# A change to a kernel

A Trainium2 kernel in Tile for eight cores. Each change is traced through the code before it is run; then its result is given, and at the end why.

## The inputs

From the reference program:

~~~python
kernel_name = 'mk_seq_postln_d1_jaxref_r8_9094c1'
~~~

The reference program's inputs, by name, type and shape, before any split over the cores:

~~~text
L0_attn_x: bfloat16 [2, 512, 512]
L0_attn_in_proj_w: bfloat16 [18560, 512]
L0_attn_conv_w: bfloat16 [10240, 1, 4]
L0_attn_conv_b: bfloat16 [10240]
L0_attn_dt_bias: bfloat16 [128]
L0_attn_A_log: bfloat16 [128]
L0_attn_D: bfloat16 [128]
L0_attn_norm_w: bfloat16 [8192]
L0_attn_out_proj_w: bfloat16 [512, 8192]
L0_ffn_lora_A: bfloat16 [8, 16, 512]
L0_ffn_lora_B: bfloat16 [8, 512, 16]
L0_ffn_W: bfloat16 [512, 512]
L0_ffn_bias: bfloat16 [512]
L0_ffn_lora_weights: bfloat16 [8]
~~~

## The kernel

This version passes the check below.

~~~python
import numpy as np
import concourse.bass as bass
import concourse.tile as tile
from concourse import mybir
BF = mybir.dt.bfloat16
F32 = mybir.dt.float32
ALU = mybir.AluOpType
ACT = mybir.ActivationFunctionType
GROUPS = [list(range(8))]
SH = ("core_a", "core_b", "hbm")
NH = 16
CH = 1024
NE = 8
K1 = 7
K2 = 14
NP = 14
def input_shard_spec():
    return {
        "L0_attn_dt_bias": (SH,),
        "L0_attn_A_log": (SH,),
        "L0_attn_D": (SH,),
        "L0_attn_norm_w": (SH,),
        "L0_attn_out_proj_w": (None, SH),
    }
def _consts():
    k = np.arange(128)
    tri = (k[:, None] <= k[None, :]).astype(np.float32)
    ident = np.eye(128, dtype=np.float32)
    t = (k % 32) // 4
    j = k % 4
    isl = t < 3
    iss = (t >= 3) & (t < 6)
    isn = t >= 6
    m = np.zeros((128, 16), np.float32)
    m[:, 0] = -np.isin(t, [1, 2, 4, 5, 7]).astype(np.float32)
    m[:, 1] = -np.isin(t, [2, 5]).astype(np.float32)
    for jj in range(4):
        m[:, 2 + jj] = isl * (j == jj)
        m[:, 6 + jj] = (~isl) * (j == jj)
    m[:, 10] = -1.0 * iss + 1.0 * isn
    m[:, 11] = 1.0 * isl
    i32 = np.zeros((128, 32), np.float32)
    i32[k, k % 32] = 1.0
    kk = k % 32
    sp = np.arange(32)
    ml = np.where(((kk[:, None] < 31) & (kk[:, None] < sp[None, :])) | (kk[:, None] == 31), -1e30, 0.0).astype(np.float32)
    mr = np.zeros((128, 224), np.float32)
    mr[:, 0:96] = (kk == 31)[:, None]
    mr[:, 96:128] = (kk[:, None] == sp[None, :]) & (kk < 31)[:, None]
    f = np.concatenate([tri, ident, m], axis=1)
    b = np.concatenate([ident, i32, ml, mr], axis=1).astype(mybir.dt.np(BF))
    return f, b
def kernel(tc, ins, outs):
    nc = tc.nc
    out = outs[0]
    x = ins["L0_attn_x"]
    w_in = ins["L0_attn_in_proj_w"]
    conv_w = ins["L0_attn_conv_w"]
    conv_b = ins["L0_attn_conv_b"]
    cf, cb = _consts()
    cdram = nc.inline_tensor(cf, name="ssd_consts")
    bdram = nc.inline_tensor(cb, name="ssd_consts_b")
    from contextlib import ExitStack
    with ExitStack() as es:
        cp = es.enter_context(tc.sbuf_pool(name="persist", bufs=1))
        wk = es.enter_context(tc.sbuf_pool(name="work", bufs=2))
        ps = es.enter_context(tc.psum_pool(name="ps", bufs=8))
        dr = es.enter_context(tc.tile_pool(name="dram", bufs=1, space=bass.MemoryType.DRAM))
        def bank(dt=F32, cols=512, p=128):
            return ps.tile([p, cols], dt, name="bk", tag="bk")
        def k1(shape, dt, name):
            return wk.tile(shape, dt, name=name, tag="k1", bufs=K1)
        def k2(shape, dt, name):
            return wk.tile(shape, dt, name=name, tag="k2", bufs=K2)
        es.enter_context(
            tc.manual_schedule(
                engines={mybir.EngineType.PE, mybir.EngineType.Activation, mybir.EngineType.DVE, mybir.EngineType.Pool}
            )
        )
        xT = cp.tile([128, 4, 1024], BF, name="xT")
        xf = x[:, :, :].flatten_outer_dims()
        def tload(o, i, eng=None):
            (eng or nc.sync).dma_start_transpose(out=o, in_=i)
        cst = cp.tile([128, 272], F32, name="cst")
        cstb = cp.tile([128, 416], BF, name="cstb")
        nc.scalar.preload_act_table_set("natural_log_exp_and_others")
        nc.scalar.dma_start(out=cstb[:], in_=bdram[:, :])
        tload(xT[:, :, 0:512], xf[0:512, :])
        pid = nc.partition_id()
        wdtT = cp.tile([128, 4, 16], BF, name="wdtT")
        whP = cp.tile([128, 4, 2, 4, 4, 32], BF, name="whP")
        wgT = cp.tile([128, 4, 1024], BF, name="wgT")
        wbT = cp.tile([128, 4, 128], BF, name="wbT")
        wcT = cp.tile([128, 4, 128], BF, name="wcT")
        wfT = cp.tile([128, 4, 512], BF, name="wfT")
        whN = cp.tile([128, 8, 512], BF, name="whN", tag="wT")
        for c in range(4):
            nc.scalar.dma_start(
                out=whN[:, 2 * c:2 * c + 2, :], in_=w_in[bass.ds(pid * 1024 + (8192 + 256 * c), 256), :].rearrange("(b p) c -> p b c", p=128)
            )
        tload(wdtT[:], w_in[bass.ds(pid * 16 + 18432, 16), :])
        tload(xT[:, :, 512:1024], xf[512:1024, :])
        tload(wbT[:], w_in[bass.ds(pid * 128 + 16384, 128), :])
        tload(wcT[:, :, 0:96], w_in[bass.ds(pid * 128 + (17408 + 32), 96), :])
        tload(wcT[:, :, 96:128], w_in[bass.ds(pid * 128 + 17408, 32), :])
        for c in range(4):
            tload(wgT[:, :, 256 * c:256 * c + 256], w_in[bass.ds(pid * 1024 + (256 * c), 256), :])
        tri = cst[:, 0:128]
        ident = cst[:, 128:256]
        msk = cst[:, 256:272]
        identb = cstb[:, 0:128]
        i32b = cstb[:, 128:160]
        mskb = cstb[:, 160:416]
        def whperm(g, dve=(1, 3)):
            for kt in range(4):
                pt = bank(BF, 512)
                for i in range(4):
                    nc.tensor.transpose(pt[:, 128 * i:128 * i + 128], whN[:, 4 * g + i, 128 * kt:128 * kt + 128], identb)
                src = pt[:].rearrange("p (i j r) -> p j i r", i=4, j=4)
                if kt not in dve:
                    nc.scalar.copy(whP[:, kt, g], src)
                else:
                    nc.vector.tensor_copy(whP[:, kt, g], src)
        hb = cp.tile([128, 32], BF, name="hb")
        nc.gpsimd.dma_start(out=hb[:, 0:16], in_=ins["L0_attn_dt_bias"][:].partition_broadcast(128))
        nc.gpsimd.dma_start(out=hb[:, 16:32], in_=ins["L0_attn_A_log"][:].partition_broadcast(128))
        nc.gpsimd.dma_start(out=cst[:], in_=cdram[:, :])
        sm = cp.tile([128, 66], BF, name="sm")
        CB, DD, NW, WP, CBB, WB = 0, 8, 16, 24, 56, 58
        for i in range(4):
            for g in range(2):
                nc.gpsimd.dma_start(
                    out=sm[32 * i:32 * i + 32, WP + 16 * g:WP + 16 * g + 16].rearrange("r (j k) -> r j k", k=4),
                    in_=conv_w[bass.ds(pid * 1024 + (512 * g + 128 * i), 128), 0, :].rearrange("(j r) k -> r j k", r=32),
                )
        for q, base in enumerate((8192, 9216)):
            nc.gpsimd.dma_start(out=sm[:, CBB + q:CBB + q + 1], in_=conv_b[bass.ds(pid * 128 + base, 128)].unsqueeze(1), allow_slow_non_contiguous=True)
            sp = 32 * q
            nc.gpsimd.dma_start(out=sm[0:128 - sp, WB + 4 * q:WB + 4 * q + 4], in_=conv_w[bass.ds(pid * 128 + (base + sp), 128 - sp), 0, :])
            if sp:
                nc.gpsimd.dma_start(out=sm[128 - sp:128, WB + 4 * q:WB + 4 * q + 4], in_=conv_w[bass.ds(pid * 128 + base, sp), 0, :])
        nc.gpsimd.dma_start(out=sm[:, CB:CB + 8], in_=conv_b[bass.ds(pid * 1024, 1024)].rearrange("(b p) -> p b", p=128), allow_slow_non_contiguous=True)
        for h in range(2):
            nc.gpsimd.dma_start(
                out=sm[64 * h:64 * h + 64, DD:DD + 8],
                in_=ins["L0_attn_D"][:].rearrange("(b t) -> t b", t=2)[h, :].partition_broadcast(64),
                allow_slow_non_contiguous=True,
            )
        nc.gpsimd.dma_start(out=sm[:, NW:NW + 8], in_=ins["L0_attn_norm_w"][:].rearrange("(b p) -> p b", p=128), allow_slow_non_contiguous=True)
        preR = cp.tile([128, NP, 516], BF, name="preR")
        onesb = cp.tile([128, 128], BF, name="onesb")
        nc.vector.memset(onesb[:], 1.0)
        nc.vector.memset(preR[:, :, 0:4], 0.0)
        def warm(n):
            pw_ = bank()
            for _ in range(n):
                nc.tensor.matmul(pw_[:].rearrange("p (a l) -> p a l", l=128), onesb[:], onesb[:].unsqueeze(1).to_broadcast([128, 4, 128]), start=True, stop=True)
        warm(9)
        epsT = cp.tile([128, 1], F32, name="epsT")
        nc.vector.memset(epsT[:], 1e-5)
        onesf = cp.tile([128, 128], F32, name="onesf")
        nc.vector.memset(onesf[:], 1.0)
        strict = cp.tile([128, 128], F32, name="strict")
        expA = cp.tile([128, 16], F32, name="expA")
        nc.scalar.activation(expA[:], hb[:, 16:32], ACT.Exp)
        smf = cp.tile([128, 66], F32, name="smf")
        dgw = cp.tile([128, 32, 32], BF, name="dgw")
        dgb = cp.tile([128, 8, 32], BF, name="dgb")
        def conv_consts():
            nc.gpsimd.tensor_copy(smf[:], sm[:])
            nc.gpsimd.tensor_tensor(
                out=dgw[:],
                in0=i32b.unsqueeze(1).to_broadcast([128, 32, 32]),
                in1=sm[:, WP:WP + 32].unsqueeze(2).to_broadcast([128, 32, 32]),
                op=ALU.mult,
            )
            nc.gpsimd.tensor_tensor(
                out=dgb[:],
                in0=i32b.unsqueeze(1).to_broadcast([128, 8, 32]),
                in1=sm[:, WB:WB + 8].unsqueeze(2).to_broadcast([128, 8, 32]),
                op=ALU.mult,
            )
        xcm = cp.tile([128, 8, 1024], BF, name="xcm")
        xtm = cp.tile([128, 2, 4, 1024], BF, name="xtm")
        sg = cp.tile([128, 8, 1024], BF, name="sg")
        bcm = cp.tile([128, 1024], BF, name="bcm")
        ccm = cp.tile([128, 1024], BF, name="ccm")
        btm = cp.tile([128, 2, 4, 128], BF, name="btm")
        dram_eA = [dr.tile([4, 16, 128], BF, name=f"eAd{b}") for b in range(2)]
        st = {}
        def dt_a(b):
            s = st[b] = dict(E={})
            pd = bank()
            for z in range(4):
                for kt in range(4):
                    nc.tensor.matmul(
                        pd[:, 16 * z:16 * z + 16], xT[:, kt, 512 * b + 128 * z:512 * b + 128 * z + 128], wdtT[:, kt, :], start=kt == 0, stop=kt == 3
                    )
            arep = k2([128, 16, 8, 4], F32, "arep")
            lrep = k2([128, 16, 8, 4], F32, "lrep")
            nc.vector.memset(arep[:, :, 6:8, :], 0.0)
            nc.vector.memset(lrep[:, :, 0:6, :], 0.0)
            r = wk.tile([128, 4, 16], F32, name="r", bufs=1)
            nc.vector.tensor_tensor(
                out=r[:], in0=pd[:, 0:64].rearrange("p (z h) -> p z h", h=16), in1=hb[:, 0:16].unsqueeze(1).to_broadcast([128, 4, 16]), op=ALU.add
            )
            na = wk.tile([128, 4, 16], F32, name="na", bufs=1)
            nc.vector.scalar_tensor_tensor(out=na[:], in0=r[:], scalar=-1.0, in1=r[:], op0=ALU.mult, op1=ALU.min)
            nc.scalar.activation(na[:], na[:], ACT.Exp)
            nc.scalar.activation(na[:], na[:], ACT.Ln, bias=1.0)
            dt = cp.tile([128, 4, 16], F32, name=f"dt{b}")
            nc.vector.scalar_tensor_tensor(out=dt[:], in0=r[:], scalar=0.0, in1=na[:], op0=ALU.max, op1=ALU.add)
            nc.vector.tensor_scalar(out=dt[:], in0=dt[:], scalar1=100.0, scalar2=0.0, op0=ALU.min, op1=ALU.max)
            ln = wk.tile([128, 4, 16], F32, name="ln", bufs=1)
            nc.vector.tensor_scalar(out=ln[:], in0=dt[:], scalar1=1e-18, scalar2=None, op0=ALU.max)
            nc.scalar.activation(ln[:], ln[:], ACT.Ln)
            dtA = wk.tile([128, 4, 16], F32, name="dtA", bufs=1)
            nc.vector.scalar_tensor_tensor(
                out=dtA[:], in0=dt[:], scalar=-1.0, in1=expA[:].unsqueeze(1).to_broadcast([128, 4, 16]), op0=ALU.mult, op1=ALU.mult
            )
            nc.vector.tensor_copy(arep[:, :, 0:6, :], dtA[:].rearrange("p z (q j) -> p (z q) j", j=4).unsqueeze(2).to_broadcast([128, 16, 6, 4]))
            nc.vector.tensor_copy(lrep[:, :, 6:8, :], ln[:].rearrange("p z (q j) -> p (z q) j", j=4).unsqueeze(2).to_broadcast([128, 16, 2, 4]))
            s.update(dt=dt, dtA=dtA, arep=arep, lrep=lrep)
        def dt_b1(b):
            s = st[b]
            pv = bank()
            af = s["arep"][:].rearrange("p a t j -> p (a t j)")
            lf = s["lrep"][:].rearrange("p a t j -> p (a t j)")
            for z in range(4):
                nc.tensor.matmul(pv[:, 128 * z:128 * z + 128], af[:, 128 * z:128 * z + 128], tri, start=True, stop=False)
                nc.tensor.matmul(pv[:, 128 * z:128 * z + 128], lf[:, 128 * z:128 * z + 128], ident, start=False, stop=True)
            hi = k1([128, 512], BF, "hi")
            nc.scalar.copy(hi[:], pv[:])
            s["hi"] = hi
            pw = bank()
            dtAf = s["dtA"][:].rearrange("p z h -> p (z h)")
            nc.tensor.matmul(pw[:, 0:64], strict[:], dtAf, start=True, stop=True)
            nc.tensor.matmul(pw[:, 64:128], onesf[:], dtAf, start=True, stop=True)
            ear = k1([128, 512], BF, "ear")
            nc.scalar.activation(ear[:], pv[:], ACT.Exp)
            for q in range(4):
                nc.sync.dma_start(
                    out=dram_eA[b][:, 4 * q:4 * q + 4, :].rearrange("z h l -> h z l"), in_=ear[32 * q:32 * q + 4, :].rearrange("h (z l) -> h z l", l=128)
                )
            ew = wk.tile([128, 128], F32, name="ew", bufs=1)
            nc.scalar.activation(ew[:], pw[:, 0:128], ACT.Exp)
            s.update(pv=pv, ew=ew)
        def dt_b2(b):
            s = st[b]
            pv, ew = s["pv"], s["ew"]
            hi = s["hi"]
            r1 = k2([128, 512], F32, "r1")
            nc.vector.scalar_tensor_tensor(out=r1[:], in0=hi[:], scalar=msk[:, 0:1], in1=pv[:], op0=ALU.mult, op1=ALU.add)
            mid = k1([128, 512], BF, "mid")
            nc.vector.tensor_copy(mid[:], r1[:])
            val = k1([128, 512], BF, "val")
            nc.vector.scalar_tensor_tensor(out=val[:], in0=mid[:], scalar=msk[:, 1:2], in1=r1[:], op0=ALU.mult, op1=ALU.add)
            s1 = k1([128, 512], BF, "s1")
            nc.vector.tensor_scalar(out=s1[:], in0=val[:], scalar1=msk[:, 10:11], scalar2=msk[:, 11:12], op0=ALU.mult, op1=ALU.add)
            mv = wk.tile([128, 4, 4, 128], BF, name=f"mv{b}", tag="eab")
            for jj in range(4):
                nc.vector.tensor_scalar(
                    out=mv[:, :, jj, :], in0=val[:].rearrange("p (z l) -> p z l", l=128),
                    scalar1=msk[:, 2 + jj:3 + jj], scalar2=msk[:, 6 + jj:7 + jj], op0=ALU.mult, op1=ALU.add,
                )
            w = cp.tile([128, 4, 16], BF, name=f"w{b}")
            nc.vector.tensor_tensor(out=w[:], in0=ew[:, 0:64].rearrange("p (z h) -> p z h", h=16), in1=s["dt"][:], op=ALU.mult)
            dcy = cp.tile([128, 4, 16], F32, name=f"dcy{b}")
            nc.vector.tensor_copy(dcy[:], ew[:, 64:128].rearrange("p (z h) -> p z h", h=16))
            s.update(w=w, dcy=dcy, mv=mv, s1=s1)
        def decay(b, z):
            s = st[b]
            e = wk.tile([128, 16, 128], BF, name="e", bufs=NE)
            bks = [bank() for _ in range(4)]
            for i in range(4):
                for q in range(4):
                    nc.tensor.matmul(
                        bks[q][32 * i:32 * i + 32, :].rearrange("p (h l) -> p h l", l=128),
                        mskb[32 * q:32 * q + 32, 0:32],
                        mskb[32 * q:32 * q + 32, 128 - 32 * i:256 - 32 * i].unsqueeze(1).to_broadcast([32, 4, 128]),
                        start=True, stop=False, tile_position=(32 * q, 32 * i), skip_group_check=True,
                    )
            for q in range(4):
                rr = slice(32 * q, 32 * q + 32)
                nc.tensor.matmul(bks[q][:], s["s1"][rr, 128 * z:128 * z + 128], s["mv"][rr, z].rearrange("p j l -> p (j l)"), start=False, stop=True, tile_position=(32 * q, 0), skip_group_check=True)
            for q in range(4):
                nc.scalar.activation(e[:, 4 * q:4 * q + 4, :], bks[q][:].rearrange("p (h l) -> p h l", l=128), ACT.Exp)
            s["E"][z] = e
        slot = [0]
        pres = {}
        def proj(key, lhs, b, act=False):
            p_ = bank()
            for kt in range(4):
                nc.tensor.matmul(p_[:], lhs(kt), xT[:, kt, 512 * b:512 * b + 512], start=kt == 0, stop=kt == 3)
            k = slot[0] % NP
            slot[0] += 1
            if act:
                nc.scalar.copy(preR[:, k, 4:516], p_[:])
            else:
                nc.vector.tensor_copy(preR[:, k, 4:516], p_[:])
            pres[key] = k
        def proj_x(b, g, j, act=False):
            proj((b, g, j), lambda kt: whP[:, kt, g, j].rearrange("p i r -> p (i r)"), b, act)
        def proj_bc(b, q):
            proj((b, "bc", q), lambda kt: (wbT, wcT)[q][:, kt, :], b)
        def conv_x(b, g):
            bs = 512 * b
            os_ = [bank() for _ in range(4)]
            for k in range(4):
                for i in range(4):
                    for j in range(4):
                        nc.tensor.matmul(
                            os_[i][32 * j:32 * j + 32, :],
                            dgw[32 * i:32 * i + 32, 16 * g + 4 * j + k, :],
                            preR[32 * i:32 * i + 32, pres[(b, g, j)], 1 + k:513 + k],
                            start=k == 0, stop=k == 3, tile_position=(32 * i, 32 * j),
                        )
            for i in range(4):
                blk = 4 * g + i
                nc.scalar.activation(xcm[:, blk, bs:bs + 512], os_[i][:], ACT.Silu, bias=smf[:, CB + blk:CB + blk + 1])
                nc.sync.dma_start_transpose(out=xtm[:, b, :, 128 * blk:128 * blk + 128], in_=xcm[:, blk, bs:bs + 512])
        def scale_D(b):
            for blk in range(8):
                sl = xcm[:, blk, 512 * b:512 * b + 512]
                nc.vector.tensor_scalar(out=sl, in0=sl, scalar1=smf[:, DD + blk:DD + blk + 1], scalar2=None, op0=ALU.mult)
        def conv_bc(b):
            bs = 512 * b
            os_ = [bank(), bank()]
            for k in range(4):
                for i in range(4):
                    for q in range(2):
                        j = (i + q) % 4
                        nc.tensor.matmul(
                            os_[q][32 * j:32 * j + 32, :],
                            dgb[32 * i:32 * i + 32, 4 * q + k, :],
                            preR[32 * i:32 * i + 32, pres[(b, "bc", q)], 1 + k:513 + k],
                            start=k == 0, stop=k == 3, tile_position=(32 * i, 32 * j),
                        )
            for q, dst in enumerate((bcm, ccm)):
                nc.scalar.activation(dst[:, bs:bs + 512], os_[q][:], ACT.Silu, bias=smf[:, CBB + q:CBB + q + 1])
            nc.sync.dma_start_transpose(out=btm[:, b], in_=bcm[:, bs:bs + 512])
        def gate(b, blks):
            bs = 512 * b
            for blk in blks:
                p_ = bank()
                for kt in range(4):
                    nc.tensor.matmul(p_[:], wgT[:, kt, 128 * blk:128 * blk + 128], xT[:, kt, bs:bs + 512], start=kt == 0, stop=kt == 3)
                nc.scalar.activation(sg[:, blk, bs:bs + 512], p_[:], ACT.Silu)
        recvA = cp.tile([96, 512], BF, name="recvA")
        recvC = cp.tile([32, 512], BF, name="recvC")
        def rslot(b, z):
            c = 4 * b + z
            return recvA[16 * c:16 * c + 16, :] if c < 6 else recvC[16 * (c - 6):16 * (c - 6) + 16, :]
        T = {}
        def bz(c):
            return c // 4, c % 4
        def S_(c):
            b, z = bz(c)
            c0 = 512 * b + 128 * z
            pS = bank()
            nc.tensor.matmul(pS[:, 0:128], bcm[:, c0:c0 + 128], ccm[:, c0:c0 + 128], start=True, stop=True)
            S = wk.tile([128, 128], BF, name="S", bufs=4)
            nc.scalar.copy(S[:], pS[:, 0:128])
            T["S", c] = S
        def M_(c):
            if c > 7:
                return
            b, z = bz(c)
            e = st[b]["E"][z]
            nc.vector.tensor_tensor(out=e[:], in0=e[:], in1=T["S", c][:].unsqueeze(1).to_broadcast([128, 16, 128]), op=ALU.mult)
        def C_(c):
            b, z = bz(c)
            if z == 0:
                return
            c0 = 512 * b + 128 * z
            eab = wk.tile([128, 16, 128], BF, name="eab", tag="eab")
            nc.sync.dma_start(out=eab[:].rearrange("p h l -> p (h l)"), in_=dram_eA[b][z].rearrange("h l -> (h l)").partition_broadcast(128))
            nc.vector.tensor_tensor(out=eab[:], in0=eab[:], in1=ccm[:, c0:c0 + 128].unsqueeze(1).to_broadcast([128, 16, 128]), op=ALU.mult)
            T["C", c] = eab
        def xs_(c):
            b, z = bz(c)
            if z == 3 or c > 7:
                return
            xs = k2([128, 16, 64], BF, "xs")
            nc.gpsimd.tensor_tensor(
                out=xs[:], in0=xtm[:, b, z, :].rearrange("p (h c) -> p h c", c=64), in1=st[b]["w"][:, z, :].unsqueeze(2).to_broadcast([128, 16, 64]), op=ALU.mult
            )
            T["xs", c] = xs
        def tmp_(c):
            b, z = bz(c)
            if z == 0 or z == 3:
                return
            tmp = k2([128, 16, 64], BF, "ptmp")
            nc.gpsimd.tensor_tensor(
                out=tmp[:], in0=T["prev", c][:].rearrange("p (h c) -> p h c", c=64), in1=st[b]["dcy"][:, z, :].unsqueeze(2).to_broadcast([128, 16, 64]), op=ALU.mult
            )
            T["tmp", c] = tmp
        def st_(c):
            b, z = bz(c)
            if z == 3 or c > 7:
                return
            nprev = k2([128, 1024], BF, "prev")
            for hf in range(2):
                pst = bank()
                nc.tensor.matmul(pst[:], btm[:, b, z, :], T["xs", c][:, 8 * hf:8 * hf + 8, :].rearrange("p h c -> p (h c)"), start=True, stop=True)
                nc.scalar.copy(nprev[:, 512 * hf:512 * hf + 512], pst[:])
            T["prev", c + 1] = nprev
        def pa_(c):
            b, z = bz(c)
            if z == 3 or z == 0 or c > 7:
                return
            p = T["prev", c + 1]
            for hf in range(2):
                o_ = p[:, 512 * hf:512 * hf + 512]
                nc.vector.tensor_tensor(out=o_, in0=o_, in1=T["tmp", c][:, 8 * hf:8 * hf + 8, :].rearrange("p h c -> p (h c)"), op=ALU.add)
        def Y_(c):
            b, z = bz(c)
            M = st[b]["E"][z]
            y = [k1([128, 4, 128], BF, "y") for _ in range(2)]
            for hf in range(2):
                pY = bank()
                for pr in range(4):
                    blk = 4 * hf + pr
                    for t in range(2):
                        h = 2 * blk + t
                        nc.tensor.matmul(
                            pY[64 * t:64 * t + 64, 128 * pr:128 * pr + 128], xtm[:, b, z, 64 * h:64 * h + 64], M[:, h, :],
                            start=True, stop=z == 0, tile_position=(0, 64 * t),
                        )
                    if z > 0:
                        for t in range(2):
                            h = 2 * blk + t
                            nc.tensor.matmul(
                                pY[64 * t:64 * t + 64, 128 * pr:128 * pr + 128], T["prev", c][:, 64 * h:64 * h + 64], T["C", c][:, h, :],
                                start=False, stop=True, tile_position=(0, 64 * t),
                            )
                nc.scalar.copy(y[hf][:], pY[:].rearrange("p (a l) -> p a l", l=128))
            T["y", c] = y
        def g_(c):
            b, z = bz(c)
            c0 = 512 * b + 128 * z
            y = T["y", c]
            g = k2([128, 8, 128], BF, "g")
            for hf in range(2):
                nc.vector.tensor_tensor(out=y[hf][:], in0=y[hf][:], in1=xcm[:, 4 * hf:4 * hf + 4, c0:c0 + 128], op=ALU.add)
            for hf in range(2):
                nc.vector.tensor_tensor(out=g[:, 4 * hf:4 * hf + 4, :], in0=y[hf][:], in1=sg[:, 4 * hf:4 * hf + 4, c0:c0 + 128], op=ALU.mult)
            T["g", c] = g
        def sq_(c, dve=False):
            g2 = k2([128, 8, 128], BF, "g2")
            if dve:
                nc.vector.tensor_tensor(out=g2[:], in0=T["g", c][:], in1=T["g", c][:], op=ALU.mult)
            else:
                nc.scalar.activation(g2[:], T["g", c][:], ACT.Square)
            T["g2", c] = g2
        rsT = cp.tile([128, 8], F32, name="rsT")
        def pq_(c):
            pq = bank()
            for blk in range(8):
                nc.tensor.matmul(pq[:, 0:1], T["g2", c][:, blk, :], onesb[:, 0:1], start=blk == 0, stop=blk == 7)
            nc.vector.tensor_scalar(out=rsT[:, c:c + 1], in0=pq[:, 0:1], scalar1=1.0 / 1024.0, scalar2=1e-5, op0=ALU.mult, op1=ALU.add)
        def rs_(c, n=1):
            nc.scalar.activation(rsT[:, c:c + n], rsT[:, c:c + n], ACT.Ln)
            nc.scalar.activation(rsT[:, c:c + n], rsT[:, c:c + n], ACT.Exp, scale=-0.5)
        def po_(c, blks=range(8)):
            if blks[0] == 0:
                T["po", c] = bank()
            po = T["po", c]
            for blk in blks:
                nc.tensor.matmul(po[:], T["g", c][:, blk, :], woT[:, blk, :], start=blk == 0, stop=blk == 7)
        def pt_(c):
            part = wk.tile([128, 512], BF, name="part", bufs=6)
            nc.scalar.activation(part[:], T["po", c][:], ACT.Copy, scale=rsT[:, c:c + 1])
            st[c // 4]["part", c % 4] = part
        def reduce(*bz):
            ros = [rslot(*k) for k in bz]
            parts = [st[b]["part", z] for b, z in bz]
            with tc.collective(replica_groups=GROUPS, shared_outs=ros, shared_ins=[p[:] for p in parts], sems=1) as cc:
                (sem,) = cc.sems
                inc = 0
                for ro, part in zip(ros, parts):
                    inc += cc.remote_dma_broadcast_einops(ro, part[:], remote_sem=sem, reduce="R (S p) n -> S p n", op=ALU.add)
                cc.wait_inc(sem, inc, acquire=ros, acquire_for_writing=[p[:] for p in parts])
        def ln_stats(src, P):
            bst = wk.tile([P, 6], F32, name="bst")
            nc.vector.bn_stats(bst[:], src)
            mvr = wk.tile([P, 2], F32, name="mvr")
            nc.vector.bn_aggr(mvr[:], bst[:])
            rstd = wk.tile([P, 1], F32, name="rstd")
            nc.scalar.activation(rstd[:], mvr[:, 1:2], ACT.Ln, bias=epsT[0:P, :])
            nc.scalar.activation(rstd[:], rstd[:], ACT.Exp, scale=-0.5)
            return mvr, rstd
        def ln_apply(src, dst, k):
            mvr, rstd = k
            nc.vector.tensor_scalar(out=dst, in0=src, scalar1=mvr[:, 0:1], scalar2=rstd[:, 0:1], op0=ALU.subtract, op1=ALU.mult)
        PARTS = [(recvA, 96, 0), (recvC, 32, 6)]
        every = [xT[lo:hi, :, :].rearrange("p k (h f) -> p (k h) f", f=512) for lo, hi in ((32, 128), (0, 32))]
        xres = []
        fs = {}
        def fa1(i):
            rc, P, c0 = PARTS[i]
            v = k2([P, 512], F32, "v")
            nc.vector.tensor_tensor(out=v[:], in0=rc[:], in1=xres[i][:], op=ALU.add)
            fs[i] = (v, ln_stats(v[:], P))
        def fa2(i):
            rc, P, c0 = PARTS[i]
            v, k = fs[i]
            x1 = k1([P, 512], BF, "x1")
            ln_apply(v[:], x1[:], k)
            fs[i] = x1
        def fb(i):
            rc, P, c0 = PARTS[i]
            x1 = fs[i]
            pf = bank()
            nc.tensor.matmul(pf[0:P, :], onesb[0:1, 0:P], biasr[0:1, :], start=True, stop=False)
            pt = bank(BF, 512)
            for kt in range(4):
                nc.tensor.transpose(pt[:, P * kt:P * kt + P], x1[:, 128 * kt:128 * kt + 128], identb[0:P, 0:P])
            x1T = k1([128, 4 * P], BF, "x1T")
            nc.vector.tensor_copy(x1T[:], pt[:, 0:4 * P])
            nc.tensor.matmul(pf[0:P, :], identb[0:P, 0:P], x1[:], start=False, stop=False)
            for kt in range(4):
                nc.tensor.matmul(pf[0:P, :], x1T[:, P * kt:P * kt + P], wfT[:, kt, :], start=False, stop=kt == 3)
            fs[i] = pf
        def fd1(i):
            rc, P, c0 = PARTS[i]
            pf = fs[i]
            fs[i] = (pf[0:P, :], ln_stats(pf[0:P, :], P))
        def fd2(i):
            rc, P, c0 = PARTS[i]
            v2, k = fs[i]
            y = k1([P, 512], BF, "yo")
            ln_apply(v2, y[:], k)
            dst = every[i]
            with tc.collective(replica_groups=GROUPS, shared_outs=[dst], sems=1) as cc:
                (sem,) = cc.sems
                inc = cc.remote_dma_broadcast_einops(dst, y[:], remote_sem=sem, repeat="R p f -> S p R f")
                cc.wait_inc(sem, inc, acquire=[dst])
            of = out[:, :, :].flatten_outer_dims()
            for z in range(P // 16):
                (nc.scalar if i and z % 2 else nc.sync).dma_start(
                    out=of[128 * (c0 + z):128 * (c0 + z) + 128, :].rearrange("(r p) f -> p r f", p=16),
                    in_=dst[16 * z:16 * z + 16],
                )
        def late_loads():
            for i, (_, P, c0) in enumerate(PARTS):
                t_ = cp.tile([P, 512], BF, name=f"xres{i}")
                for z in range(P // 16):
                    nc.gpsimd.dma_start(out=t_[16 * z:16 * z + 16, :], in_=xf[bass.ds(pid * 16 + 128 * (c0 + z), 16), :])
                xres.append(t_)
        def ffn_loads():
            loA = cp.tile([128, 512], BF, name="loA")
            nc.gpsimd.dma_start(out=loA[:], in_=ins["L0_ffn_lora_A"][:, :, :].flatten_outer_dims())
            loB = cp.tile([128, 4, 8, 16], BF, name="loB")
            for o in range(4):
                nc.gpsimd.dma_start(out=loB[:, o], in_=ins["L0_ffn_lora_B"][:, 128 * o:128 * o + 128, :].rearrange("n o r -> o n r"))
            lwb = cp.tile([128, 8], BF, name="lwb")
            nc.gpsimd.dma_start(out=lwb[:], in_=ins["L0_ffn_lora_weights"][:].partition_broadcast(128))
            biasr = cp.tile([1, 512], BF, name="biasr")
            nc.gpsimd.dma_start(out=biasr[:], in_=ins["L0_ffn_bias"][:].unsqueeze(0))
            return loA, loB, lwb, biasr
        loBc = cp.tile([128, 4, 8, 16], BF, name="loBc")
        def ffn_a():
            nc.gpsimd.tensor_scalar(out=lwb[:], in0=lwb[:], scalar1=2.0, scalar2=None, op0=ALU.mult)
            for o in range(4):
                nc.gpsimd.tensor_tensor(out=loBc[:, o], in0=loB[:, o], in1=lwb[:].unsqueeze(2).to_broadcast([128, 8, 16]), op=ALU.mult)
        def ffn_b():
            plo = bank(BF, 512)
            for o in range(4):
                nc.tensor.transpose(plo[:, 128 * o:128 * o + 128], loBc[:, o].rearrange("p n r -> p (n r)"), identb)
            loBT = k1([128, 512], BF, "loBT")
            nc.vector.tensor_copy(loBT[:], plo[:])
            return loBT
        def ffn_c(loBT, kts):
            for kt in kts:
                pwf = bank()
                nc.tensor.matmul(pwf[:], loA[:, 128 * kt:128 * kt + 128], loBT[:], start=True, stop=True)
                nc.vector.tensor_tensor(out=wfT[:, kt, :], in0=pwf[:], in1=wfT[:, kt, :], op=ALU.add)
        def gates(b, *blks):
            gate(b, blks)
        whperm(0)
        proj_x(0, 0, 0, True)
        dt_a(0)
        nc.vector.tensor_scalar(out=strict[:], in0=tri, scalar1=-1.0, scalar2=1.0, op0=ALU.mult, op1=ALU.add)
        proj_x(0, 0, 1, True)
        whperm(1, ())
        dt_a(1)
        dt_b1(0)
        dt_b2(0)
        woT = cp.tile([128, 8, 512], BF, name="woT", tag="wT")
        tload(woT[:], ins["L0_attn_out_proj_w"][:, :])
        tload(wfT[:], ins["L0_ffn_W"][:, :])
        proj_x(0, 0, 2, True)
        dt_b1(1)
        proj_x(0, 0, 3, True)
        decay(0, 0)
        dt_b2(1)
        proj_x(0, 1, 0)
        decay(0, 1)
        proj_x(0, 1, 1)
        decay(0, 2)
        proj_x(0, 1, 2)
        conv_consts()
        decay(0, 3)
        proj_x(0, 1, 3)
        proj_bc(0, 0)
        late_loads()
        loA, loB, lwb, biasr = ffn_loads()
        decay(1, 0)
        proj_bc(0, 1)
        decay(1, 1)
        proj_x(1, 0, 0)
        decay(1, 2)
        proj_x(1, 0, 1)
        proj_x(1, 0, 2)
        decay(1, 3)
        proj_x(1, 0, 3)
        nc.scalar.preload_act_table_set("silu_and_others")
        ffn_a()
        conv_x(0, 0)
        loBT = ffn_b()
        proj_x(1, 1, 0)
        gates(0, 0)
        proj_x(1, 1, 1)
        conv_x(0, 1)
        ffn_c(loBT, (0, 1))
        proj_x(1, 1, 2)
        gates(0, 1)
        proj_x(1, 1, 3)
        conv_bc(0)
        ffn_c(loBT, (2, 3))
        gates(0, 2, 3)
        for blk in range(8):
            nc.vector.tensor_scalar(out=woT[:, blk, :], in0=woT[:, blk, :], scalar1=smf[:, NW + blk:NW + blk + 1], scalar2=None, op0=ALU.mult)
        gates(0, 4, 5)
        xs_(0)
        xs_(1)
        xs_(2)
        for c in range(4):
            S_(c)
        M_(0)
        C_(1)
        M_(1)
        gates(0, 6, 7)
        proj_bc(1, 0)
        proj_bc(1, 1)
        scale_D(0)
        conv_x(1, 0)
        st_(0)
        def it(c, *fill):
            if c < 7:
                if c > 0:
                    C_(c + 1)
                if c + 2 != 2:
                    xs_(c + 2)
                tmp_(c + 1)
            Y_(c)
            st_(c + 1)
            for f in fill[:1]:
                f()
            g_(c)
            pa_(c + 1)
            M_(c + 2)
            for f in fill[1:]:
                f()
        def f0():
            conv_x(1, 1)
        def f1():
            conv_bc(1)
            gates(1, 0, 1)
        def f2():
            sq_(0)
            for c in range(4, 8):
                S_(c)
            gates(1, 2, 3)
            sq_(1)
            gates(1, 4)
            for rc, P, _ in PARTS:
                nc.gpsimd.tensor_copy(rc[:, 0:8], xtm[0:P, 1, 3, :].rearrange("p (k c) -> p k c", c=128)[:, :, 0])
                nc.gpsimd.tensor_copy(rc[:, 8:9], btm[0:P, 1, 3, 0:1])
        def f3():
            pq_(0)
            gates(1, 5, 6)
            sq_(2)
            pq_(1)
            gates(1, 7)
            scale_D(1)
        it(0, f0)
        it(1, f1)
        it(2, f2)
        def f3b():
            sq_(3)
            nc.scalar.preload_act_table_set("natural_log_exp_and_others")
            po_(0)
            pq_(2)
            po_(1)
            rs_(0, 3)
            pt_(0)
            pt_(1)
        it(3, f3, f3b)
        def f4():
            pq_(3)
            rs_(3)
            po_(2)
            pt_(2)
        def f4b():
            sq_(4)
            po_(3)
            pt_(3)
        it(4, f4, f4b)
        C_(6)
        tmp_(6)
        Y_(5)
        reduce((0, 0), (0, 1), (0, 2), (0, 3))
        st_(6)
        pq_(4)
        rs_(4)
        po_(4)
        M_(7)
        g_(5)
        pa_(6)
        C_(7)
        pt_(4)
        sq_(5)
        Y_(6)
        po_(5, range(6))
        pq_(5)
        rs_(5)
        po_(5, range(6, 8))
        g_(6)
        pt_(5)
        reduce((1, 0), (1, 1))
        Y_(7)
        sq_(6)
        g_(7)
        sq_(7, True)
        po_(6, range(6))
        pq_(6)
        rs_(6)
        po_(6, range(6, 8))
        pt_(6)
        reduce((1, 2))
        fa1(0)
        po_(7, range(4))
        pq_(7)
        rs_(7)
        po_(7, range(4, 8))
        pt_(7)
        reduce((1, 3))
        fa2(0)
        fb(0)
        warm(8)
        fd1(0)
        fa1(1)
        fd2(0)
        fa2(1)
        fb(1)
        fd1(1)
        fd2(1)
~~~

## The check

Each version is built for the chip and then run in the instruction-level simulator with its race detector on. The run must end, and the outputs must be finite and agree with the reference within bounds. A version can fail by a data race, a semaphore race, a deadlock, NaN or inf, wrong values, a read of memory that it has not written, or a refusal by the build. The simulator fills memory that was never written with NaN and refuses most reads of bytes that still belong to an earlier tile. Tile gives a tile its slot at its first write; tiles of one tag take their slots in the order in which the code first writes them, while other ready work may be reordered; a deadlock over slots is found when the kernel is built. The race detector takes semaphore waits and drains, with what follows from them, as order. Queue order serves between TensorE's matmuls and transposes, except in the row-tile case below; on another engine it does not order a compute instruction's write after an earlier compute instruction's read, whatever the distance. It also counts as data races, when nothing orders them, two engines on one PSUM bank and 32-partition quadrant, reads included; two matmuls from different row tiles of one tiling mode into one bank and quadrant; and two Pool instructions in which different Q7 cores both read or both write the same 16 partitions, the cores being counted from each operand's start partition. A wait on an engine's compute instruction covers its earlier compute instructions. Most reads of SBUF or PSUM bytes last written under another tensor's name are refused, padding included.

## Change 1, to the kernel above

~~~diff
--- before.py
+++ after.py
@@ -116,7 +116,7 @@
                 pt = bank(BF, 512)
                 for i in range(4):
                     nc.tensor.transpose(pt[:, 128 * i:128 * i + 128], whN[:, 4 * g + i, 128 * kt:128 * kt + 128], identb)
-                src = pt[:].rearrange("p (i j r) -> p j i r", i=4, j=4)
+                src = pt[:].rearrange("p (i j r) -> p j i r" if g == 0 else "p (i j r) -> p i j r", i=4, j=4)
                 if kt not in dve:
                     nc.scalar.copy(whP[:, kt, g], src)
                 else:
@@ -125,8 +125,8 @@
         nc.gpsimd.dma_start(out=hb[:, 0:16], in_=ins["L0_attn_dt_bias"][:].partition_broadcast(128))
         nc.gpsimd.dma_start(out=hb[:, 16:32], in_=ins["L0_attn_A_log"][:].partition_broadcast(128))
         nc.gpsimd.dma_start(out=cst[:], in_=cdram[:, :])
-        sm = cp.tile([128, 66], BF, name="sm")
-        CB, DD, NW, WP, CBB, WB = 0, 8, 16, 24, 56, 58
+        sm = cp.tile([128, 98], BF, name="sm")
+        CB, DD, NW, WP, CBB, WB, WN = 0, 8, 16, 24, 56, 58, 66
         for i in range(4):
             for g in range(2):
                 nc.gpsimd.dma_start(
@@ -140,6 +140,9 @@
             if sp:
                 nc.gpsimd.dma_start(out=sm[128 - sp:128, WB + 4 * q:WB + 4 * q + 4], in_=conv_w[bass.ds(pid * 128 + base, sp), 0, :])
         nc.gpsimd.dma_start(out=sm[:, CB:CB + 8], in_=conv_b[bass.ds(pid * 1024, 1024)].rearrange("(b p) -> p b", p=128), allow_slow_non_contiguous=True)
+        nc.gpsimd.dma_start(
+            out=sm[:, WN:WN + 32].rearrange("p (b k) -> p b k", k=4), in_=conv_w[bass.ds(pid * 1024, 1024), 0, :].rearrange("(b p) k -> p b k", p=128)
+        )
         for h in range(2):
             nc.gpsimd.dma_start(
                 out=sm[64 * h:64 * h + 64, DD:DD + 8],
@@ -163,7 +166,7 @@
         strict = cp.tile([128, 128], F32, name="strict")
         expA = cp.tile([128, 16], F32, name="expA")
         nc.scalar.activation(expA[:], hb[:, 16:32], ACT.Exp)
-        smf = cp.tile([128, 66], F32, name="smf")
+        smf = cp.tile([128, 98], F32, name="smf")
         dgw = cp.tile([128, 32, 32], BF, name="dgw")
         dgb = cp.tile([128, 8, 32], BF, name="dgb")
         def conv_consts():
@@ -301,6 +304,22 @@
             pres[key] = k
         def proj_x(b, g, j, act=False):
             proj((b, g, j), lambda kt: whP[:, kt, g, j].rearrange("p i r -> p (i r)"), b, act)
+        def proj_n(b, g, i, act=False):
+            proj((b, g, "n", i), lambda kt: whP[:, kt, g, i].rearrange("p i r -> p (i r)"), b, act)
+        def conv_n(b, g, i, eng):
+            k = pres[(b, g, "n", i)]
+            blk = 4 * g + i
+            t = k2([128, 512], F32, "cv")
+            wc = lambda kk: smf[:, WN + 4 * blk + kk:WN + 4 * blk + kk + 1]
+            eng.tensor_scalar(out=t[:], in0=preR[:, k, 1:513], scalar1=wc(0), scalar2=None, op0=ALU.mult)
+            for kk in (1, 2, 3):
+                dst = xcm[:, blk, 512 * b:512 * b + 512] if kk == 3 else t[:]
+                eng.scalar_tensor_tensor(out=dst, in0=preR[:, k, 1 + kk:513 + kk], scalar=wc(kk), in1=t[:], op0=ALU.mult, op1=ALU.add)
+        def silu_n(b, g, i):
+            blk = 4 * g + i
+            sl = xcm[:, blk, 512 * b:512 * b + 512]
+            nc.scalar.activation(sl, sl, ACT.Silu, bias=smf[:, CB + blk:CB + blk + 1])
+            nc.sync.dma_start_transpose(out=xtm[:, b, :, 128 * blk:128 * blk + 128], in_=sl)
         def proj_bc(b, q):
             proj((b, "bc", q), lambda kt: (wbT, wcT)[q][:, kt, :], b)
         def conv_x(b, g):
@@ -595,38 +614,47 @@
         proj_x(0, 0, 3, True)
         decay(0, 0)
         dt_b2(1)
-        proj_x(0, 1, 0)
+        proj_n(0, 1, 0)
+        conv_consts()
         decay(0, 1)
-        proj_x(0, 1, 1)
+        proj_n(0, 1, 1)
         decay(0, 2)
-        proj_x(0, 1, 2)
-        conv_consts()
+        proj_n(0, 1, 2)
+        conv_n(0, 1, 0, nc.vector)
         decay(0, 3)
-        proj_x(0, 1, 3)
+        proj_n(0, 1, 3)
         proj_bc(0, 0)
+        conv_n(0, 1, 1, nc.vector)
         late_loads()
         loA, loB, lwb, biasr = ffn_loads()
         decay(1, 0)
         proj_bc(0, 1)
         decay(1, 1)
         proj_x(1, 0, 0)
+        conv_n(0, 1, 2, nc.vector)
         decay(1, 2)
         proj_x(1, 0, 1)
         proj_x(1, 0, 2)
+        conv_n(0, 1, 3, nc.vector)
         decay(1, 3)
         proj_x(1, 0, 3)
         nc.scalar.preload_act_table_set("silu_and_others")
         ffn_a()
         conv_x(0, 0)
         loBT = ffn_b()
-        proj_x(1, 1, 0)
+        proj_n(1, 1, 0)
+        conv_n(1, 1, 0, nc.gpsimd)
         gates(0, 0)
-        proj_x(1, 1, 1)
-        conv_x(0, 1)
+        proj_n(1, 1, 1)
+        conv_n(1, 1, 1, nc.gpsimd)
+        for i in range(4):
+            silu_n(0, 1, i)
         ffn_c(loBT, (0, 1))
-        proj_x(1, 1, 2)
+        proj_n(1, 1, 2)
+        conv_n(1, 1, 2, nc.gpsimd)
         gates(0, 1)
-        proj_x(1, 1, 3)
+        proj_n(1, 1, 3)
+        conv_n(1, 1, 3, nc.gpsimd)
         conv_bc(0)
         ffn_c(loBT, (2, 3))
         gates(0, 2, 3)
@@ -664,7 +692,8 @@
             for f in fill[1:]:
                 f()
         def f0():
-            conv_x(1, 1)
+            for i in range(4):
+                silu_n(1, 1, i)
         def f1():
             conv_bc(1)
             gates(1, 0, 1)
~~~

### Trace

1. The hunks in order.
 - `whperm`: for `g == 1` the view becomes `p i j r`. It touches `whP[:, kt, 1]` and the PSUM tag `bk`.
 - `sm` grows from 66 to 98 columns, with `WN = 66`.
 - A new Pool DMA fills `sm[:, 66:98]` from `conv_w`.
 - `smf` grows to 98 fp32 columns.
 - New `proj_n`, `conv_n` and `silu_n` touch `preR`, tag `k2` (name `cv`), `xcm` and `xtm`.
 - The schedule replaces `proj_x(b, 1, *)` by `proj_n` and moves `conv_consts()` earlier. It puts four `conv_n` on Vector and four on Pool.
 - It drops `conv_x(0, 1)` and `conv_x(1, 1)`; `silu_n` takes their places.

2. Does the natural layout agree with its reader? `pt` column 128i + 32j + r is channel 32j + r of block 4g+i. With `p i j r`, `whP[:, kt, 1, i, j, r]` holds that channel. `proj_n` takes `whP[:, kt, g, i]` and flattens its last two dimensions, giving 128 columns in order. PSUM partition p of the projection is therefore channel 512 + 128i + p. Trips i=0, 2, 3 give channels 512, 768 and 896 upward. Group 0 keeps `p j i r`, and `conv_x(b, 0)` still reads it by `proj_x(b, 0, j)`. The remaining `proj_x` calls all have g=0, so no reader meets the wrong layout.

3. Are the weights on the matching partitions? The DMA source `"(b p) k -> p b k"` with p=128 puts row pid·1024 + 128b + p, tap k, at `sm[p, 66 + 4b + k]`. `conv_n` reads `WN + 4 * blk + kk` with `blk = 4 * g + i`. For i=0 that is columns 82 to 85, for i=2 columns 90 to 93, for i=3 columns 94 to 97, the last inside 98. The old `WP` load used base 512g + 128i, the same channel base. The destination takes its partition from dimension 0 alone, and its runs are four bf16 long with a contiguous last dimension. It moves 1024 short runs on the Pool queue, a modest number. Source and destination are both bf16.

4. Who writes `smf` before its first read? `conv_consts()` copies all of `sm` to `smf` on Pool, and now stands after `proj_n(0, 1, 0)`, ahead of the first `conv_n(0, 1, 0, nc.vector)`. Each `sm` range has its DMA traced earlier: `CB`, `DD`, `NW`, `WP`, `CBB`, `WB` and now `WN`. The copy covers 0 to 97 with no hole: 0–7, 8–15, 16–23, 24–55, 56–57, 58–65, 66–97. `i32b` comes from `cstb`, loaded at the start. The Vector reads of `smf` come after the Pool write in the trace, so the dependency is recorded and gets its semaphore.

5. Does the arithmetic match the removed matmuls? Tap 0 reads `preR[:, k, 1:513]`, tap 3 reads 4:516; the old moving operand was `1 + k:513 + k`. The left pad, columns 0 to 3, is the zero memset. Taps 1 and 2 go `t = preR*w + t` in fp32. Tap 3 writes bf16 into `xcm`. `silu_n` adds the bias `CB + blk` and applies Silu in place. The extra step is one bf16 rounding before Silu, a relative 2^-8 at most, on data already bf16 at input and output. That is far from a gross error, although the exact bound is not printed.

6. Do the `preR` slots hold? The order is 0–3 for (0,0,*), 4–7 for (0,1,n), 8 and 9 for bc of batch 0, and 10–13 for (1,0,*). (1,1,n,0) wraps to 0 and follows `conv_x(0, 0)` in the code. (1,1,n,3) takes slot 3. bc of batch 1 takes 4 and 5, whose readers `conv_n(0, 1, 0)` and `conv_n(0, 1, 1)` come far earlier. Each overwrite follows its last reader in the trace, so each write-after-read is tracked, including those crossing Vector and TensorE.

7. Can tag `k2` deadlock? The sequence becomes arep, lrep, arep, lrep, r1, r1, eight `cv`, then xs, prev and so on. Tile seven overall is `cv` 0 and tile fourteen is `cv` 7; xs(0) is the fifteenth and may take the first arep's slot, released after `dt_b1(0)`. A `cv` is read only by the three instructions right after its writer, on the same engine, and is then free. Later tiles keep their mutual distances, since eight were inserted before all of them. Every release lies earlier in the code than the claim that needs it, so no cycle forms. A `cv` of 512 fp32 is 2048 bytes, equal to arep, so the slot does not grow.

8. Space: persist was 124592 bytes before padding. That is xT, whP, wgT and wT at 8192 each, preR 14448, three arrays of 16384, and the rest. Work is 7168 + 28672 + 1024 + 512 + 32768 + 8192 + 1024 + 6144 and about 192, or 85696. Together that is 210288. The change adds 64 and 128 bytes, giving 210480, plus roughly 150 of padding. The Trainium skill's SBUF page leaves about 208 KiB, so about 2.2 KB remains.

9. Is anything unordered among the new accesses?
 - `t` is read and rewritten in place by successive instructions. Vector is not made safe by its drain, but the dependence is through tile accesses, which receive waits.
 - On Pool every operand starts at partition 0, so core k always serves partitions 16k to 16k+15 and no foreign core touches them.
 - `xcm` of a block is written by `conv_n`, then rewritten by `silu_n`, then read by the transposing DMA, then scaled by `scale_D`. `scale_D(0)` follows `silu_n(0, 1, i)`, and `scale_D(1)` in `f3` follows `silu_n(1, 1, i)` in `f0`.
 - The new transposes stay on `nc.sync`, the stream already in use.

10. PSUM: `conv_x(·, 1)` removed four banks each time. `proj_n` takes one bank, read by the same Vector copy as before. `conv_n` touches no PSUM, so Pool stays off it. No wait was written by hand in the removed calls.

11. Are the operands legal? Vector takes bf16 and fp32 inputs with an fp32 `[P, 1]` scalar, all at partition 0, so there is no mixed quadrant. The odd start at column 1 is 2-byte aligned for bf16, which is allowed. On Pool, `tensor_scalar` exists in the printed code with immediates only. `scalar_tensor_tensor` with a pointer scalar on Pool is new. The Trainium skill's GPSIMD page says the engine runs software kernels chosen by opcode, with SBUF access, but it neither lists nor excludes this one. This stays the open point.

12. Are the later consumers fed? `xs_(0..2)` read `xtm` of batch 0 after `silu_n(0, 1, *)`. `xs_(4)` in `it(2)` reads batch 1 after `f0`. The fill of `rc` in `f2` reads `xtm[0:P, 1, 3]`, all of whose blocks are written by then. Silu calls follow the `silu_and_others` preload and precede the switch in `f3b`.

13. Weighing: layout, weights, taps, slots, order and space all close. The riskiest new access is the Vector and Pool read of `smf[:, WN...]`, closed by the moved `conv_consts()` and the new `sm[:, WN:WN + 32]` DMA. What is left is a possible build refusal of the Pool `scalar_tensor_tensor`, for which no printed rule speaks. The forecast is that the version should pass.

Verdict before the run: it passes the check (chance of passing: 64 in 100).

### Result

The version was refused by the build.

~~~text
ValueError: I-860: Engine Pool is invalid for TensorScalarPtr instruction. Must be DVE. A scalar_tensor_tensor runs only on the Vector engine (DVE), and the compiler refuses the program. Use nc.vector.scalar_tensor_tensor
~~~

## Trying a fix

Step 11 left this open: the message refuses `TensorScalarPtr` on `Engine Pool`, which `eng.scalar_tensor_tensor` becomes under `conv_n(1, 1, i, nc.gpsimd)`. The repair must give Pool an accepted form; `tensor_tensor` with a broadcast weight also avoids the pointer scalar of tap 0 and keeps the engine split.

~~~diff
--- before.py
+++ after.py
@@ -312,8 +312,16 @@
             t = k2([128, 512], F32, "cv")
             wc = lambda kk: smf[:, WN + 4 * blk + kk:WN + 4 * blk + kk + 1]
-            eng.tensor_scalar(out=t[:], in0=preR[:, k, 1:513], scalar1=wc(0), scalar2=None, op0=ALU.mult)
+            if b == 0:
+                eng.tensor_scalar(out=t[:], in0=preR[:, k, 1:513], scalar1=wc(0), scalar2=None, op0=ALU.mult)
+            else:
+                eng.tensor_tensor(out=t[:], in0=preR[:, k, 1:513], in1=wc(0).to_broadcast([128, 512]), op=ALU.mult)
+                u = k2([128, 512], F32, "cu")
             for kk in (1, 2, 3):
                 dst = xcm[:, blk, 512 * b:512 * b + 512] if kk == 3 else t[:]
-                eng.scalar_tensor_tensor(out=dst, in0=preR[:, k, 1 + kk:513 + kk], scalar=wc(kk), in1=t[:], op0=ALU.mult, op1=ALU.add)
+                if b == 0:
+                    eng.scalar_tensor_tensor(out=dst, in0=preR[:, k, 1 + kk:513 + kk], scalar=wc(kk), in1=t[:], op0=ALU.mult, op1=ALU.add)
+                else:
+                    eng.tensor_tensor(out=u[:], in0=preR[:, k, 1 + kk:513 + kk], in1=wc(kk).to_broadcast([128, 512]), op=ALU.mult)
+                    eng.tensor_tensor(out=dst, in0=u[:], in1=t[:], op=ALU.add)
         def silu_n(b, g, i):
             blk = 4 * g + i
~~~

Batch 1 now uses only `tensor_tensor` on Pool, as `xs_` and `tmp_` do, with bf16 and fp32 inputs mixed. Four more `k2` tiles of 2048 bytes fit the existing slots, and every earlier `k2` tile has its last use above their claims, so no cycle forms. The same core serves each partition. The remaining risks are the broadcast view and a fault hidden by the refusal; a pass is likely. Chance of passing: 84 in 100.

The patched version passed the check.

The run confirms that the build accepts `tensor_tensor` with a broadcast weight on Pool and that the outputs agree; it was not run on a chip. The patch cures the fault and keeps all four Pool convolutions. It gives up the fused form: 7 Pool instructions per block instead of 4. Tap 0's rewrite was not tested alone. Issuing batch 1 on `nc.vector` would also mend it, at the cost of the split. "every earlier `k2` tile has its last use above their claims" is false: `t` of the same `conv_n` is read after `u` is claimed, but both fit the 14 slots.

## Why change 1 failed

The deciding rule comes from the build's own message: a `scalar_tensor_tensor` runs only on the Vector engine. With `kk` in `(1, 2, 3)` and four Pool calls, the change made 12 such instructions. Before it, these convolutions were TensorE matmuls, and every fused product and sum was written on `nc.vector`, so the rule was never met.

On a chip. The build refuses this version, so no program exists and nothing reaches a chip.

The trace in hindsight. Step 11 reached the right place but did not decide it. Step 13 then forecast a pass, treating the absence of a printed rule as mild evidence of legality. The assumption was that a software-dispatched engine accepts any opcode the method name offers.

The kernel before the change gave a hint. Every `scalar_tensor_tensor` there is written `nc.vector.scalar_tensor_tensor`, as in `dt_a` and `dt_b2`, while the Pool arithmetic is only `tensor_copy`, `tensor_tensor` and `tensor_scalar` with immediates. That is no proof of a ban, but it left the new engine and opcode pair without any support, on a path that is always built. The patched version returns to one of those known forms.

The counts in steps 6, 7 and 8 hold on recount for the changed version: the `preR` slots, `cv` as the seventh to fourteenth `k2` tiles, and 210480 bytes before the added padding. In the patched version four `cu` tiles join the last four `cv`, which makes 18 `k2` tiles before `xs_(0)`.

To carry over. When a change passes an engine as a parameter, check every opcode in the helper against each engine it is called with. A `scalar_tensor_tensor` belongs on `nc.vector` only, and on Pool the product and the sum need separate instructions.
